# A change to a kernel

A Trainium2 kernel in Tile for eight cores. Each change is traced through the code before it is run; then its result is given, and at the end why.

## The inputs

From the reference program:

~~~python
kernel_name = 'mk_audio_tower_d1_tok_audfeat512_r4_c9ef6a'
~~~

The reference program's inputs, by name, type and shape, before any split over the cores:

~~~text
x: bfloat16 [32, 375, 128]
L0_tok_weight: bfloat16 [128, 384]
L0_tok_bias: bfloat16 [128]
L0_attn_W_qk: bfloat16 [128, 128]
L0_attn_W_v: bfloat16 [128, 128]
L0_attn_b_v: bfloat16 [128]
L0_ffn_gate_weight: bfloat16 [128, 16]
L0_ffn_w1: bfloat16 [16, 128, 128]
L0_ffn_b1: bfloat16 [16, 128]
L0_ffn_w2: bfloat16 [16, 128, 128]
L0_ffn_b2: bfloat16 [16, 128]
~~~

## The kernel

This version passes the check below. Parts that the changes do not touch are left out, as marked.

~~~python
import concourse.bass as bass
import concourse.tile as tile
from concourse import mybir
from concourse.libnrt import (
    PhysicalAddress,
    get_dma_mask_from_physical,
    logical_to_physical_core_id,
)
F32 = mybir.dt.float32
F16 = mybir.dt.float16
BF16 = mybir.dt.bfloat16
U32 = mybir.dt.uint32
# ... lines 13 to 16 left out
NB = 4
N = 373
NIN = 375
D = 128
E = 16
KC = 46
GROUPS = [[0, 1], [2, 3]]
NG = len(GROUPS)
GM = max(len(g) for g in GROUPS)
RM = GM * E
HS = 64
WHERE = {b: (g, i) for g, bs in enumerate(GROUPS) for i, b in enumerate(bs)}
LT = 96
HN = 2 * LT
NEG = -1.0e30
EPS = 1e-5
PT_ACT = ()
BIAS = {('A', 0): 12.3, ('A', 1): 13.1, ('A', 2): 2.2, ('A', 3): -8.2, ('F', 0): 18.6, ('F', 1): 13.3, ('F', 2): -11.0, ('F', 3): 15.7, ('M', 0): 14.3, ('M', 1): -5.2, ('M', 2): -3.6, ('M', 3): -14.0, ('R', 0): 0.7, ('R', 1): 4.2}
# ... lines 35 to 41 stand in the diff
FILL = True
KS = 71.9
TAX = {"DVE": 0.2}
# ... lines 45 to 74 stand in the diff
class Plan:
    def __init__(self):
        self.ops = {}
    def add(self, name, eng, cost, deps=(), fn=None, alloc=None, free=(), table=None, bias=0.0, at=0.0, fam=None):
        if not isinstance(eng, dict):
            eng = {eng: cost}
        assert name not in self.ops, name
        self.ops[name] = dict(name=name, eng=eng, deps=list(deps), fn=fn, alloc=alloc, free=list(free),
                              table=table, bias=bias, at=at, fam=fam, base=name[:-1])
    def order(self):
        names = {"P": "POOL", "D": "DVE", "A": "ACT"}
        seq = []
        for tok in ORDER_TABLE.split():
            if tok == "#":
                seq.append(("fill", "PE"))
# ... lines 90 to 93 left out
def kernel(tc, ins, outs):
    nc = tc.nc
    def full(h):
        return h[tuple(slice(None) for _ in h.shape)]
    ins = {k: full(v) for k, v in ins.items()}
    out = full(outs[0])
    x = ins["x"]
    SC = 1.0 / (D ** 0.5)
    V = {"DVE": nc.vector, "POOL": nc.gpsimd}
    with (
        tc.sbuf_pool(name="const", bufs=1) as cp,
        tc.sbuf_pool(name="keep", bufs=1) as kp,
        tc.tile_pool(name="dram", bufs=1, space=bass.MemoryType.DRAM) as dp,
        tc.psum_pool(name="p1", bufs=BANKS) as p1,
        tc.psum_pool(name="pj", bufs=1) as pj,
    ):
        junk = pj.tile([D, 512], F32, name="junkp")
        def psum(shape, dtype, name):
            return p1.tile(shape, dtype, tag="one", name=name)
        wrm = cp.tile([D, 512], BF16, name="wrm")
# ... lines 114 to 122 stand in the diff
        xin = cp.tile([125, NB, 3, D], BF16, name="xin")
        for b in range(NB):
            (nc.sync if b % 2 else nc.scalar).dma_start(out=xin[:, b], in_=x[b].rearrange("(p c) d -> p c d", c=3))
        nc.scalar.dma_start(out=bpad[0:1, :], in_=ins["L0_tok_bias"].unsqueeze(0))
        wqk = cp.tile([D, D], BF16, name="wqk")
        nc.scalar.dma_start(out=wqk[:], in_=ins["L0_attn_W_qk"])
        wv = cp.tile([D, D], BF16, name="wv")
        nc.sync.dma_start(out=wv[:], in_=ins["L0_attn_W_v"])
# ... lines 131 to 141 stand in the diff
        ones = cp.tile([D, D], BF16, name="ones")
        epsc = cp.tile([D, 1], F32, name="epsc")
        idf = cp.tile([D, D], F32, name="idf")
        idb = cp.tile([D, D], BF16, name="idb")
        idh = cp.tile([D, D], F16, name="idh")
# ... lines 147 to 152 stand in the diff
        ctmp = cp.tile([D, 384], F32, name="ctmp")
        ybuf = [cp.tile([D, 768], F16, name=f"yb{i}") for i in range(2)]
        blks = [cp.tile([D, 768], F16, name=f"blk{g}") for g in range(NG)]
        fis = [cp.tile([D, KC], F16, name=f"fi{g}") for g in range(NG)]
        ibs = [cp.tile([D, 768], F16, name=f"ib{b}") for b in range(NB)]
        iota1 = cp.tile([D, 384], F16, name="iota1")
        pcol = cp.tile([D, 3], F32, name="pcol")
        kiota = cp.tile([LT, 2, 2, RM], U32, name="kiota")
        ksign = cp.tile([LT, RM], F32, name="ksign")
        m16 = cp.tile([RM, E], F32, name="m16")
        maskE = cp.tile([D, 768], F16, name="maskE")
        selB = cp.tile([D, GM, D], F16, name="selB")
        zero = cp.tile([D, 768], F16, name="zero")
# ... lines 166 to 171 stand in the diff
        for b in range(NB):
            nc.sync.dma_start(out=ibs[b][:, 736:768], in_=zero[:, 0:32])
        keys = [kp.tile([LT, 2, 2, HS], F32, name=f"keys{g}") for g in range(NG)]
        recv = dp.tile([NB, 8, N, D], BF16, name="recv")
        wT = cp.tile([D, 3, D], BF16, name="wT")
        wvT = cp.tile([D, D], BF16, name="wvT")
        bvb = cp.tile([D, D], F32, name="bvb")
        P = Plan()
        T = {}
        def sb(name, shape, dtype):
            if name not in T:
                T[name] = kp.tile(shape, dtype, name=name)
            return T[name]
        def ps(name, shape, dtype):
            if name not in T:
                T[name] = psum(shape, dtype, name)
            return T[name]
        def f_wt(e):
            pw = ps("pw", [D, 4, D], BF16)
            for s in range(3):
                nc.tensor.transpose(pw[:, s], wtok[:, s], idb[:])
        def f_wte(e):
            nc.vector.tensor_copy(wT[:], T["pw"][:, 0:3])
        def f_wvt(e):
            nc.tensor.transpose(T["pw"][:, 3], wv[:], idb[:])
        def f_wve(e):
            nc.vector.tensor_copy(wvT[:], T["pw"][:, 3])
        P.add("wt", "PE", .17, ["idb"], f_wt, alloc="pw", at=3.1, bias=50)
        P.add("wte", "DVE", .27, ["wt"], f_wte, bias=50)
        def f_bv(e):
            nc.tensor.matmul(ps("pbv", [D, D], F32)[:], lhsT=ones[:], rhs=bvpad[:], start=True, stop=True)
        def f_bve(e):
            nc.scalar.copy(bvb[:], T["pbv"][:])
        P.add("bv", "PE", .1, ["ones"], f_bv, alloc="pbv", at=6.0)
# ... lines 206 to 219 stand in the diff
        def f(e):
            for i in range(8):
                nc.tensor.matmul(junk[:], lhsT=wrm[:, 0:D], rhs=wrm[:], start=True, stop=True)
        const("warm", "PE", 3.45, [], f, at=.45, bias=C0)
        def f(e):
            nc.vector.memset(ones[:], 1.0)
            nc.vector.memset(epsc[:], EPS)
        const("ones", "DVE", .15, [], f, at=.6, bias=C0)
        const("idz", "POOL", .14, [], lambda e: gp.memset(idf[:], 0.0), at=.95, bias=C0 + 9)
        def f(e):
            gp.affine_select(out=idf[:], in_=idf[:], compare_op=ALU.not_equal, fill=1.0, base=0,
                             pattern=[[-1, D]], channel_multiplier=1)
        const("idf", "POOL", .36, ["idz"], f, bias=C0 + 9)
        const("idb", "DVE", .14, ["idf"], lambda e: nc.vector.tensor_copy(idb[:], idf[:]), bias=C0 + 9)
        const("idh", "DVE", .14, ["idf"], lambda e: nc.vector.tensor_copy(idh[:], idf[:]), bias=C0 - 3)
        def f(e):
            nc.vector.tensor_scalar(out=nidb[:], in0=idf[:], scalar1=-1.0, scalar2=None, op0=ALU.mult)
        const("nidb", "DVE", .14, ["idf"], f, bias=C0 - 5)
        def f(e):
            for b in range(NB):
                gp.memset(xTs[b][:, NIN:387], 0.0)
        const("xz", "POOL", .16, [], f, at=.95, bias=C0 + 1)
# ... lines 242 to 248 stand in the diff
        const("di", "POOL", .5, [], f, at=.95, bias=C0)
        def f(e):
            nc.vector.tensor_scalar(out=dmat[:], in0=dtmp[:], scalar1=0.5, scalar2=None, op0=ALU.mult)
        const("dm", "DVE", .27, ["di"], f, bias=C0)
        def f(e):
            gp.affine_select(out=dmat[:, 256:384], in_=dmat[:, 256:384], compare_op=ALU.is_ge, fill=NEG,
                             base=0, pattern=[[-1, D]], channel_multiplier=1)
        const("dmat", "POOL", .25, ["dm"], f, bias=C0 - 2)
        def f(e):
            gp.iota(ctmp[:], pattern=[[-128, 3], [0, D]], base=0, channel_multiplier=1,
                    allow_small_or_imprecise_dtypes=True)
        const("ci", "POOL", .41, [], f, at=.95, bias=C0)
        def f(e):
            nc.vector.tensor_scalar(out=cmat[:], in0=ctmp[:], scalar1=0.5, scalar2=None, op0=ALU.mult)
        const("cm", "DVE", .27, ["ci"], f, bias=C0)
        def f(e):
            gp.affine_select(out=cmat[:, 0:D], in_=cmat[:, 0:D], compare_op=ALU.is_ge, fill=NEG,
                             base=0, pattern=[[1, D]], channel_multiplier=-1)
        const("cmat", "POOL", .25, ["cm"], f, bias=C0 - 2)
        def f(e):
            gp.iota(kiota[:], pattern=[[-LT, 2], [-HN, 2], [0, RM]], base=511, channel_multiplier=-1)
            gp.memset(ksign[:], 0.0)
        def f_kz(g):
            def f(e):
                gp.memset(keys[g][:], 0.0)
            return f
        for g in range(NG):
            const(f"kz{g}", "POOL", .27, [], f_kz(g), at=7.0)
        const("k1", "POOL", .26, [], f, at=6.0)
        def f(e):
            gp.affine_select(out=ksign[:], in_=ksign[:], compare_op=ALU.is_ge, fill=-1.0, base=N - 1 - 3 * LT,
                             pattern=[[0, RM]], channel_multiplier=-1)
        const("k2", "POOL", .25, ["k1"], f)
# ... lines 282 to 286 left out
        const("c1b", "DVE", .31, ["k2"], f, at=6.0)
        def f(e):
            gp.tensor_copy(m16[:], idf[0:RM, 0:E])
            for i in range(1, GM):
                gp.tensor_tensor(out=m16[:], in0=m16[:], in1=idf[0:RM, i * E:(i + 1) * E], op=ALU.add)
            gp.memset(maskE[:], 0.0)
        const("c2", "POOL", 1.1, ["idf"], f, at=6.0)
        def f(e):
            gp.tensor_copy(maskE[0:RM, 0:736].rearrange("p (e k) -> p e k", e=E),
                           m16[:].unsqueeze(2).to_broadcast([RM, E, KC]))
        const("c2b", "POOL", .75, ["c2"], f)
        const("s1c", "POOL", .25, [], lambda e: gp.memset(selB[:], 1.0), at=6.0)
        def f(e):
            gp.affine_select(out=selB[:], in_=selB[:], compare_op=ALU.is_ge, fill=0.0, base=0,
                             pattern=[[-E, GM], [0, D]], channel_multiplier=1)
        const("s2c", "POOL", .45, ["s1c"], f)
        def f(e):
            gp.affine_select(out=selB[:], in_=selB[:], compare_op=ALU.is_ge, fill=0.0, base=E - 1,
                             pattern=[[E, GM], [0, D]], channel_multiplier=-1)
        const("c3b", "POOL", .45, ["s2c"], f)
        def f(e):
            gp.iota(iota1[:], pattern=[[-1, 384]], base=511, channel_multiplier=0,
                    allow_small_or_imprecise_dtypes=True)
            gp.iota(pcol[:], pattern=[[-D, 3]], base=511, channel_multiplier=-1,
                    allow_small_or_imprecise_dtypes=True)
        const("c4", "POOL", .5, [], f, at=6.0)
        def ln(b, tag, src, dst, dep, bias):
            nm = f"{tag}{b}"
            def f_sa(e):
                st = sb("st" + nm, [D, 3, 6], F32)
# ... lines 317 to 323 stand in the diff
                st, mv = T["st" + nm], T["mv" + nm]
                for t in range(NHA if tag == "f" else 2, 3):
                    nc.vector.bn_stats(out=st[:, t], in_=T[src][:, t])
                for t in range(3):
                    nc.vector.bn_aggr(out=mv[:, t], in_=st[:, t])
            def f_l1(e):
                rs, mv = T["rs" + nm], T["mv" + nm]
                nc.scalar.activation(out=rs[:], in_=mv[:, :, 1], func=ACTF.Ln, bias=epsc[:])
            def f_l2(e):
                rs = T["rs" + nm]
                nc.scalar.activation(out=rs[:], in_=rs[:], func=ACTF.Exp, scale=-0.5)
            def f_nm(e):
                nc.vector.scalar_tensor_tensor(out=T["nm" + nm][:], in0=T["mv" + nm][:, :, 0], scalar=-1.0,
# ... lines 337 to 343 stand in the diff
                        gp.tensor_scalar(out=o, in0=i, scalar1=r, scalar2=m, op0=ALU.mult, op1=ALU.add)
                    else:
                        nc.scalar.activation(out=o, in_=i, func=ACTF.Identity, scale=r, bias=m)
                return f
            n1 = NHA if tag == "f" else 2
            P.add("sx" + nm, "DVE", .205 * n1, dep[:1], f_sa, fam=bias)
            P.add("st" + nm, "DVE", .205 * (3 - n1) + .22, ["sx" + nm] + dep[1:], f_sb, fam=bias)
            P.add("l1" + nm, "ACT", .2, ["st" + nm, "ones"], f_l1, fam=bias, table="exp")
            P.add("l2" + nm, "ACT", .12, ["l1" + nm], f_l2, fam=bias, table="exp")
            P.add("nm" + nm, "DVE", .07, ["l2" + nm], f_nm, fam=bias)
            for t in range(3):
                P.add(f"ap{nm}_{t}", {"DVE": .26, "POOL": .42, "ACT": .39}, None, ["nm" + nm], f_ap(t), fam=bias)
            return [f"ap{nm}_{t}" for t in range(3)]
        XAT = [3.6, 3.9, 4.5, 5.2]
        def batch(b):
            g, bl = WHERE[b]
            G = len(GROUPS[g])
            B = ("A", b)
            add = lambda name, eng, cost, deps, fn, **kw: P.add(
                f"{name}{b}", eng, cost, [d if d in P.ops else f"{d}{b}" for d in deps], fn, fam=kw.pop("fam", B), **kw)
            t_ = lambda n: T[f"{n}{b}"]
            s_ = lambda n, sh, dt: sb(f"{n}{b}", sh, dt)
            p_ = lambda n, sh, dt: ps(f"{n}{b}", sh, dt)
            xT, vaug = xTs[b], vaugs[b]
            def f(e):
                px = p_("px", [D, 3, 128], BF16)
                for c in range(3):
                    nc.tensor.transpose(px[:, c, 0:125], xin[:, b, c], idb[0:125, 0:125])
            add("xt", "PE", .2, ["idb"], f, alloc=f"px{b}", at=XAT[b])
            def f(e):
                nc.scalar.copy(xT[:, 0:NIN].rearrange("d (p c) -> d c p", c=3), t_("px")[:, :, 0:125])
            add("xc", "ACT", .38, ["xt"], f, free=[f"px{b}"])
            def f(e):
                pc = p_("pc", [D, 3, D], F32)
                nc.tensor.matmul(pc[:], lhsT=ones[:], rhs=bpad[:].unsqueeze(1).to_broadcast([D, 3, D]),
# ... lines 379 to 383 left out
            add("cv", "PE", .8, ["xc", "wte", "ones", "xz"], f, alloc=f"pc{b}")
            def f(e):
                h = s_("h", [D, 3, D], F32)
                nc.scalar.activation(out=h[:], in_=t_("pc")[:], func=ACTF.Relu)
            add("rl", "ACT", .38, ["cv"], f, free=[f"pc{b}"])
            def f(e):
                hv = s_("hv", [D, 3, D], F32)
                V[e].tensor_tensor(out=hv[:], in0=t_("h")[:], in1=bvb[:].unsqueeze(1).to_broadcast([D, 3, D]),
                                   op=ALU.add)
            add("hv", {"POOL": .95, "DVE": .47}, None, ["rl", "bve"], f)
            aps = ln(b, "a", f"h{b}", f"xn{b}", [f"rl{b}"], B)
            def tr(nm, src, dst, deps, B):
# ... lines 396 to 402 stand in the diff
                    i = t_("pt" + nm)[:]
                    o = d[:].rearrange("d (t p) -> d t p", t=3)
                    if e == "ACT":
                        nc.scalar.copy(o, i)
                    else:
                        nc.vector.tensor_copy(o, i)
                add("xe" + nm, {"ACT": .38, "DVE": .27}, None, ["xp" + nm], f2, free=[f"pt{nm}{b}"], fam=B)
            tr("a", "xn", "xnT", aps, B)
            def f(e):
                pq = p_("pq", [D, 384], F32)
                nc.tensor.matmul(pq[:], lhsT=wqk[:], rhs=t_("xnT")[:], start=True, stop=True)
            add("q", "PE", .2, ["xea"], f, alloc=f"pq{b}")
            def f(e):
                qT = s_("qT", [D, 384], F16)
                nc.scalar.activation(out=qT[:], in_=t_("pq")[:], func=ACTF.Copy, scale=SC)
            add("qe", "ACT", .38, ["q"], f, free=[f"pq{b}"])
# ... lines 419 to 423 left out
            add("v", "PE", .2, ["xea", "wve"], f, alloc=f"pv{b}")
            def f(e):
                if e == "ACT":
                    nc.scalar.copy(vaug[:, :, 0:D], t_("pv")[:])
                else:
                    nc.vector.tensor_copy(vaug[:, :, 0:D], t_("pv")[:])
            add("ve", {"ACT": .38, "DVE": .48}, None, ["v"], f, free=[f"pv{b}"])
            for t in range(3):
# ... lines 432 to 436 left out
                add(f"s{t}_", "PE", .066 * (t + 1), ["qe"], f, alloc=f"pS{t}_{b}")
# ... lines 438 to 444 left out
                add(f"m{t}_", "DVE", .07 + .133 * (t + 1), [f"s{t}_", "dmat"], f,
                    free=[f"pS{t}_{b}"])
            views = [[(0, 384, 0)], [(0, 256, 1), (256, 128, 2)]]
            for hf in range(2):
                def f(e, hf=hf):
                    pT = p_(f"pT{hf}_", [D, 384], F32)
                    for off, w, jt in views[hf]:
                        nc.tensor.matmul(pT[:, off:off + w], lhsT=idb[:], rhs=cmat[:, 0:w], start=(off == 0),
# ... lines 453 to 456 left out
                add(f"pt{hf}_", "PE", .39, ["qe", "cmat", "idb"], f, alloc=f"pT{hf}_{b}")
                def f(e, hf=hf):
                    for off, w, jt in views[hf]:
                        for t in range(jt, 3):
                            c0 = off + (t - jt) * D
                            nc.tensor.matmul(t_(f"pT{hf}_")[:, c0:c0 + D], lhsT=t_("mx")[:, t:t + 1].to_broadcast([D, D]),
                                             rhs=nidb[:], start=False, stop=(t == 2), skip_group_check=True)
                add(f"mm{hf}_", "PE", .2, [f"pt{hf}_", "m2_", "nidb"] + (["m0_", "m1_"] if hf == 0 else ["m1_"]), f)
                def f(e, hf=hf):
                    pr = s_(f"pr{hf}_", [D, 384], F16)
                    nc.scalar.activation(out=pr[:], in_=t_(f"pT{hf}_")[:], func=ACTF.Exp)
                add(f"ex{hf}_", "ACT", .37, [f"mm{hf}_"], f, table="exp", free=[f"pT{hf}_{b}"])
# ... lines 469 to 476 left out
            add("pv", "PE", .4, ["ex0_", "ex1_", "ve", "vz"], f, alloc=f"po{b}", fam=("F", b))
# ... lines 478 to 493 left out
            add("hb", "ACT", .26 * (3 - NHA), ["rc", "ha"], f, free=[f"po{b}"], fam=("F", b))
            def f(e):
                V[e].tensor_tensor(out=t_("hh")[:, NHA:3], in0=t_("ht")[:, NHA:3], in1=t_("hv")[:, NHA:3], op=ALU.add)
            add("h2", {"POOL": .1 + .31 * (3 - NHA), "DVE": .07 + .135 * (3 - NHA)}, None, ["hb"], f, fam=("F", b))
            aps = ln(b, "f", f"hh{b}", f"xm{b}", [f"ha{b}", f"h2{b}"], ("F", b))
            if b in SH2:
                def f(e):
                    hi = s_("hi", [D, 3, D], BF16)
                    gp.tensor_copy(hi[:], t_("hh")[:])
                add("hi", "POOL", .42, ["ha", "h2"], f, fam=("M", b))
# ... lines 504 to 512 left out
        def route(g):
            B = ("R", g)
            G = len(GROUPS[g])
            R = G * E
            A = 4 * G
# ... lines 518 to 543 left out
            def f(e):
                af = s_("af", [LT, A, E], F32)
                nc.vector.tensor_tensor(out=af[:], in0=t_("le")[:], in1=t_("lr")[:].unsqueeze(2).to_broadcast([LT, A, E]),
# ... lines 547 to 554 left out
            add("sk", "DVE", .07 + .067 * G, [f"sa{g}", "c1b", f"kz{g}"], f)
            def f(e):
                pk = ps(f"pk{g}", [2 * HS, HN], F32)
# ... lines 558 to 560 left out
            add("pk", "PE", .2, [f"sk{g}"], f, alloc=f"pk{g}")
            for r in range(6):
# ... lines 563 to 569 left out
                if r < 5:
# ... lines 571 to 574 left out
                    add(f"tr{r}_", "DVE", .27, [f"tx{r}_{g}"], f, free=([f"pk{g}"] if r == 0 else []))
            def f(e):
                oth = s_("oth", [R, KC], F32)
                nc.vector.tensor_copy(oth[:], t_("top")[HS:HS + R, 0:KC])
            add("mo", "DVE", .09, [f"tx5_{g}"], f)
            def f(e):
                vals = s_("vals", [R, KC], F32)
                nc.vector.tensor_tensor(out=vals[:], in0=t_("top")[0:R, 0:KC], in1=t_("oth")[:, ::-1], op=ALU.max)
            add("mv", "DVE", .12, [f"mo{g}"], f)
            def f(e):
                ii = s_("ii", [R, KC], U32)
# ... lines 586 to 588 left out
            def f(e):
                fg = s_("fg", [R, KC], F16)
                V[e].tensor_copy(fg[:], t_("vals")[:])
            add("mgg", {"DVE": .09, "POOL": .14}, None, [f"mv{g}"], f)
# ... lines 593 to 595 left out
            mE = maskE[0:R, 0:736].rearrange("p (e k) -> p e k", e=E)
            def f(e):
                V[e].tensor_tensor(out=blks[g][0:R, 0:736].rearrange("p (e k) -> p e k", e=E), in0=mE,
                                   in1=t_("fg")[:].unsqueeze(1).to_broadcast([R, E, KC]), op=ALU.mult)
            add("bk_", {"DVE": .46, "POOL": 1.55}, None, [f"mgg{g}", "c2b"], f)
        ORDER = []
        def moe(b):
            g, bl = WHERE[b]
            R = len(GROUPS[g]) * E
# ... lines 605 to 607 left out
            t_ = lambda n: T[f"{n}{b}"]
            s_ = lambda n, sh, dt: sb(f"{n}{b}", sh, dt)
            p_ = lambda n, sh, dt: ps(f"{n}{b}", sh, dt)
            for hf in range(2):
                def f(e, hf=hf):
                    pi = p_(f"pi{hf}_", [D, 368], F32)
                    for k in range(8):
                        r = bl * E + hf * 8 + k
                        nc.tensor.matmul(pi[:, k * KC:(k + 1) * KC], lhsT=idh[:, r:r + 1].to_broadcast([D, D]),
                                         rhs=fis[g][:], start=True, stop=True)
                add(f"pi{hf}_", "PE", .19, [f"mg{g}", "idh"], f, alloc=f"pi{hf}_{b}")
                def f(e, hf=hf):
                    nc.scalar.copy(ibs[b][:, hf * 368:(hf + 1) * 368], t_(f"pi{hf}_")[:])
                add(f"ib{hf}_", "ACT", .36, [f"pi{hf}_"], f, free=[f"pi{hf}_{b}"])
            def f(e):
                pcl = p_("pcl", [D, 2, 6], F32)
                for t in range(6):
                    nc.tensor.matmul(pcl[:, 0, t:t + 1], lhsT=ibs[b][:, t * D:(t + 1) * D], rhs=idh[:, 0:1],
# ... lines 626 to 629 left out
            add("pc_", "PE", .33, ["ib0_", "ib1_", f"bk_{g}", "c3b"], f, alloc=f"pcl{b}")
# ... lines 631 to 633 left out
            add("cl_", "DVE", .08, ["pc_"], f, free=[f"pcl{b}"])
            halves = [(0, 1), (1, 2)] if b in PHALF else [(0, 2)]
            for lo, hi in halves:
                for t in range(3):
                    def f(e, t=t, lo=lo, hi=hi):
                        s_("P", [D, 3, 736], F16)
                        nc.vector.tensor_scalar(out=t_("P")[:, t, lo * 368:hi * 368],
                                                in0=ibs[b][:, lo * 368:hi * 368], scalar1=pcol[:, t:t + 1],
                                                scalar2=None, op0=ALU.is_equal)
                    add(f"P{t}{lo}_", "DVE", .13 + .096 * (hi - lo), [f"ib{k}_" for k in range(lo, hi)] + ["c4"], f)
            PD = [[f"P{t}{(hf if b in PHALF else 0)}_" for hf in range(2)] for t in range(3)]
            for hf in range(2):
# ... lines 646 to 652 stand in the diff
                def f(e, hf=hf):
                    s_("xi", [D, E, KC], F16)
                    nc.scalar.copy(t_("xi")[:, hf * 8:(hf + 1) * 8].rearrange("p e k -> p (e k)"), t_(f"px{hf}_")[:])
# ... lines 656 to 667 stand in the diff
                                         in_=t_(f"ph{hf}_")[:].rearrange("p (e k) -> p e k", e=8),
                                         func=ACTF.Gelu_apprx_tanh)
                add(f"ge{hf}_", "ACT", .36, [f"f1{hf}_"], f, table="gelu", free=[f"ph{hf}_{b}"])
# ... lines 671 to 696 stand in the diff
                    pz = p_(f"pz{k}_", [D, hi - lo, D], F16)
                    for tt in range(lo, hi):
                        nc.tensor.transpose(pz[:, tt - lo], ybuf[b % 2][:, tt * D:(tt + 1) * D], idh[:])
# ... lines 700 to 712 stand in the diff
                    cols = t_("cols")
                    V[e].tensor_scalar(out=t_("PT")[:, tt], in0=iota1[:], scalar1=cols[:, 0, tt:tt + 1],
                                       scalar2=cols[:, 1, tt:tt + 1], op0=ALU.is_equal, op1=ALU.mult)
                if tt in PT_ACT:
                    def f(e, tt=tt):
                        pp = p_(f"pp{tt}_", [D, 3, D], F16)
                        for t in range(3):
                            nc.tensor.transpose(pp[:, t], t_("P")[:, t, tt * D:(tt + 1) * D], idh[:])
                    add(f"pp{tt}_", "PE", .18, [PD[t][hf] for t in range(3) for hf in range(2) if tt * D < (hf + 1) * 368 and (tt + 1) * D > hf * 368], f, alloc=f"pp{tt}_{b}")
                    def f(e, tt=tt):
                        s_("PT", [D, 6, 384], F16)
                        nc.scalar.activation(out=t_("PT")[:, tt], in_=t_(f"pp{tt}_")[:].rearrange("p t s -> p (t s)"),
                                             func=ACTF.Copy, scale=t_("cols")[:, 1, tt:tt + 1])
                    add(f"PT{tt}_", "ACT", .47, [f"pp{tt}_", "cl_"], f, free=[f"pp{tt}_{b}"])
                    continue
                add(f"PT{tt}_", {"DVE": .29, "POOL": 1.62}, None, ["cl_", "c4"], f)
            if b in SH2:
                def f(e):
                    pf = p_("pf", [D, 3, D], F32)
                    nc.tensor.matmul(pf[:], lhsT=idb[:], rhs=t_("hi")[:], start=True, stop=False,
                                     skip_group_check=True)
                add("sh2_", "PE", .2, ["hi"], f, alloc=f"pf{b}")
            pieces = [(0, 2), (2, 3)] if b in SPLIT else [(0, 3)]
            def scat(ts, tts):
                def f(e):
                    p_("pf", [D, 3, D], F32)
                    for t in ts:
                        for tt in tts:
                            nc.tensor.matmul(t_("pf")[:, t], lhsT=t_("PT")[:, tt, t * D:(t + 1) * D],
                                             rhs=t_("ye")[:, tt], start=(b not in SH2 and t == 0 and tt == tts[0]), stop=(t == 2 and tt == 1),
                                             skip_group_check=True)
                return f
            add("sx", "PE", .066 * 12, ["ye1_"] + (["sh2_"] if b in SH2 else []) + [f"PT{tt}_" for tt in range(2, 6)],
                scat(range(3), range(2, 6)), alloc=(None if b in SH2 else f"pf{b}"))
            for k, (lo, hi) in enumerate(pieces):
                add(f"sc{k}_", "PE", .132 * (hi - lo), ["ye0_", "sx", "PT0_", "PT1_"], scat(range(lo, hi), (0, 1)))
                def f(e, lo=lo, hi=hi):
                    s_("fin", [D, 3, D], BF16)
                    if b not in SH2:
                        nc.vector.tensor_tensor(out=t_("fin")[:, lo:hi], in0=t_("pf")[:, lo:hi], in1=t_("hh")[:, lo:hi],
                                                op=ALU.add)
                    elif e == "ACT":
                        nc.scalar.copy(t_("fin")[:, lo:hi], t_("pf")[:, lo:hi])
                    else:
                        nc.vector.tensor_copy(t_("fin")[:, lo:hi], t_("pf")[:, lo:hi])
                n = (hi - lo) * D
                add(f"fi{k}_", {"ACT": .06 + n / 1200, "DVE": .08 + n / 960} if b in SH2 else {"DVE": .08 + n / 960}, None, [f"sc{k}_"], f,
                    free=([f"pf{b}"] if hi == 3 else []))
                w = (hi - lo) / 3
                add(f"sh{k}_", "POOL", .4, [f"fi{k}_"] + ([ORDER[-1]] if ORDER else []),
                    lambda e, lo=lo, hi=hi: ship(b, lo, hi))
# ... lines 764 to 766 left out
        def ship(b, lo, hi):
            fin = T[f"fin{b}"]
# ... lines 769 to 771 left out
            r0, r1 = lo * D, min(hi * D, N)
            full_ = [(lo, min(hi, 2))] if lo < 2 else []
            def parts(dst):
                p = [(dst[a * D:z * D].rearrange("(t p) d -> p t d", p=D), fin[:, a:z]) for a, z in full_]
                if hi == 3:
                    p.append((dst[256:N], fin[0:N - 256, 2]))
                return p
            for arm in tc.SwitchCoreId([ET.Pool, ET.SP], n=128):
                rank = arm.logical % 8
                base = arm.logical - rank
                if rank == 0:
# ... lines 783 to 785 left out
                    for r in range(1, 8):
                        src = logical_to_physical_core_id(base + r, arm.node_id_4)
                        total += len(parts(recv[b, 0])) * bin(get_dma_mask_from_physical(src, arm.pa.phys)).count("1")
                    cc.wait_inc(sem, total, acquire=[recv[b, :, r0:r1]])
                    for o, src in parts(out[b]):
                        nc.sync.dma_start(out=o, in_=src)
                    ov = out.rearrange("(r b) s d -> b r s d", b=NB)[b, 1:8, r0:r1]
                    nc.sync.dma_start(out=ov.rearrange("r s d -> r (s d)"),
                                      in_=recv[b, 1:8, r0:r1].rearrange("r s d -> r (s d)"))
                else:
                    dst = logical_to_physical_core_id(base, arm.node_id_4)
                    pa = PhysicalAddress.from_phys(dst, node_id=arm.node_id_4)
                    mask = get_dma_mask_from_physical(arm.pa.phys, dst)
                    for o, src in parts(recv[b, rank]):
                        cc.remote_dma(o, src, remote_sem=sem, pid=pa.pnc, routing_id=pa.rid, dma_engine_mask=mask)
        nship = [0]
        for b in range(NB):
# ... lines 803 to 805 left out
        for b in range(NB):
            moe(b)
        with tc.collective(replica_groups=[list(range(8))], shared_outs=[recv[:]], sems=len(ORDER)) as cc:
            with tc.manual_schedule(engines={ET.PE, ET.DVE, ET.Activation, ET.Pool}):
                for name, eng in P.order():
                    if name == "fill":
                        nc.tensor.matmul(junk[:, 0:256], lhsT=wrm[:, 0:D], rhs=wrm[:, 0:256], start=True, stop=True)
                    elif P.ops[name]["fn"]:
                        P.ops[name]["fn"](eng)
~~~

## The check

Each version is built for the chip and then run in the instruction-level simulator with its race detector on. The run must end, and the outputs must be finite and agree with the reference within bounds. A version can fail by a data race, a semaphore race, a deadlock, NaN or inf, wrong values, a read of memory that it has not written, or a refusal by the build. The simulator fills memory that was never written with NaN and refuses most reads of bytes that still belong to an earlier tile. Tile gives a tile its slot at its first write; tiles of one tag take their slots in the order in which the code first writes them, while other ready work may be reordered; a deadlock over slots is found when the kernel is built.

## Change 1, to the kernel above

~~~diff
--- before.py
+++ after.py
@@ -35,7 +35,6 @@
 STAGE = {'mg': -1.2, 'PT2_': 7.8, 'tx5_': 7.5, 'sh2_': -4.2, 'tr4_': 7.3, 'apa0_': -4.0, 'ss': -7.1, 'rc': 1.4, 'pk': -15.8, 'm0_': -1.5, 'xpa': -11.6, 'h2': -5.0, 'sta': -8.3, 'sx': -8.3, 'rl': 4.1, 'ye1_': 1.0, 'apf3_': -15.2, 'sxa': -7.0, 'tx1_': 19.4, 'l2a': 3.0, 'PT1_': -5.9, 'f23_': 19.5, 'xea': -0.3, 'sh0_': 7.1, 'sh1_': 19.6, 'f24_': -4.1, 'fl1_': -22.1, 'l2f': 0.2, 'xt': -1.8, 'xpf': -11.5, 'tr1_': 11.6, 'apa1_': 15.0, 'PT3_': 3.9, 'lg': -9.2, 'f11_': 19.2, 'xi1_': 6.9, 'tr2_': -6.5, 'apf1_': -10.5, 'fi0_': 3.1, 'bk1_': 5.2, 'pt1_': -9.1, 'se': 6.7, 'tx3_': 26.3, 'cv': -13.0, 'rx1_': -17.0, 'gx00_': 0.6, 'apa2_': 5.5, 'PT5_': -5.6, 'sl': -3.4, 'PT4_': 6.5, 'PT0_': 2.7, 'nmf': -1.5, 'xef': -0.5, 'ye0_': 1.5, 'bk0_': 0.5, 've': 9.2, 'hb': -7.5, 'l1f': -3.3, 's2_': 8.0, 'ib0_': 8.4, 'tr3_': 1.1, 'mo': 5.4, 'gx10_': -1.2, 'fi1_': -7.6, 's0_': 10.2, 'hi': 9.1, 'apf2_': -5.7, 'm2_': 4.4, 'ge1_': -24.8, 'ge0_': -5.1, 'fl0_': -18.9, 'tx2_': 12.7, 'xc': 8.0, 'pv': 0.4, 'mgg': -8.5, 'pc_': -4.9, 'sr': 8.3, 'q': -8.8, 'sxf': -1.1, 'hv': 3.1, 'ex0_': 6.4, 'v': -15.3, 'ex1_': -4.9, 'rx0_': -9.4, 'sk': -2.9, 'ib1_': 9.5, 'mm1_': 3.1, 'tx4_': -1.1, 'gx12_': 3.6, 'f21_': 4.5, 'gx11_': -2.7, 'cl_': -10.1, 'gx02_': 1.7, 'gx01_': -0.1, 'xi0_': 3.1, 'mi': 19.3, 'sa': 1.0, 'f25_': 5.7, 'mv': -8.5, 'm1_': 17.9, 'sc1_': -3.1, 'P00_': 3.3, 's1_': 4.4, 'apa3_': 12.8, 'ha': -5.2, 'sm': -21.9, 'f10_': -2.9, 'sc0_': 1.8, 'pi0_': -1.0, 'l1a': -1.0, 'apf0_': 18.3, 'f20_': -3.7, 'qe': 1.0, 'P11_': 0.6, 'nma': 5.1, 'mm0_': 7.2, 'pt0_': -9.0, 'f22_': -5.5, 'tr0_': -8.4, 'P21_': 2.4, 'P10_': -0.2, 'tx0_': 2.9, 'P20_': -4.0, 'P01_': 2.4, 'pi1_': -3.5, 'stf': 11.0}
 NHA = 2
 PHALF = (2, 3)
-B2D = ()
 SH2 = (0, 1, 2, 3)
 SPLIT = (3,)
 BANKS = 7
@@ -45,30 +44,30 @@
 HOP = 0.17
 ORDER_TABLE = """
 warm ones vz di idz xz dm idf dmat nidb ci idb idh cm cmat xt0 wt xc0 xt1 wte xt2 xc1 cv0 xc2 cv1 rl0 k1 c2
-sxa0 xt3 rl1 bv wvt cv2 sta0 xc3 sxa1 kz0 bve l1a0 s1c cv3 wve hv0/P l2a0 sta1 rl2 nma0 l1a1 apa0_2/D apa0_0/A
-apa0_1/D hv2/P sxa2 l2a1 rl3 # # # # # xpa0 nma1 xea0/D apa1_2/A apa1_0/P sta2 # # # q0 apa1_1/P v0 sxa3 qe0
-hv1/P xpa1 ve0/A sta3 s0_0 s1_0 pt1_0 xea1/A m0_0 m1_0 c2b s2_0 l1a3 q1 l1a2 m2_0 v1 l2a3 l2a2 pt0_0 qe1 c4
-nma2 nma3 mm0_0 ve1/A apa3_2/D kz1 s2_1 apa3_0/D ex0_0 s0_1 hv3/P mm1_0 m2_1 s1_1 apa2_0/A pt0_1 m1_1 ex1_0
-pt1_1 k2 m0_1 apa3_1/A mm1_1 apa2_1/D apa2_2/P pv0 c1b ex1_1 s2c mm0_1 rc0 xpa2 ha0 ex0_1 xpa3 c3b xea2/A # pv1
-sxf0 hb0 q2 xea3/A rc1 v2 h20/P ha1 qe2 q3 hi0 v3 ve2/A stf0 s2_2 hb1 pt1_2 sxf1 l1f0 sh2_0 h21/P ve3/A m2_2
-s1_2 s0_2 l2f0 hi1 qe3 stf1 pt0_2 m1_2 sh2_1 l1f1 s1_3 nmf0 m0_2 l2f1 mm1_2 apf0_0/P m1_3 s0_3 mm0_2 ex1_2
-apf0_1/D s2_3 apf0_2/P pt1_3 nmf1 ex0_2 m0_3 apf1_1/P apf1_0/D xpf0 apf1_2/A m2_3 pv2 xef0/A xpf1 rc2 mm1_3
-xef1/A ha2 lg0 pt0_3 ex1_3 lg1 sxf2 mm0_3 hb2 sl0 ex0_3 h22/P sm0 # # # # pv3 hi2 se0 stf2 ss0 sh2_2 l1f2 rc3
-sr0 l2f2 sa0 nmf2 sk0 apf2_0/A apf2_1/P ha3 # # # # # pk0 apf2_2/A tx0_0 hb3 # # # xpf2 tr0_0 h23/P xef2/A
-tx1_0 sxf3 hi3 # # # # lg2 tr1_0 sh2_3 tx2_0 stf3 tr2_0 l1f3 tx3_0 l2f3 tr3_0 tx4_0 nmf3 tr4_0 apf3_1/P
-apf3_2/A tx5_0 apf3_0/A mo0 mv0 # # # # # # # # # # # # # # # # # # # # # # xpf3 mi0 mgg0/P mg0 xef3/D # pi1_0
-bk_0/D pi0_0 ib1_0 lg3 ib0_0 sl1 pi1_1 sm1 ib1_1 pc_0 P00_0 pi0_1 se1 P10_0 gx00_0 ib0_1 P20_0 gx01_0 ss1
-gx02_0 P00_1 gx10_0 P10_1 xi0_0 gx11_0 gx12_0 sr1 P20_1 gx00_1 xi1_0 gx01_1 sa1 gx02_1 cl_0 sk1 f11_0 PT1_0/P
-PT2_0/D xi0_1 pk1 PT3_0/D f10_0 tx0_1 PT4_0/D tr0_1 tx1_1 PT0_0/P # # # # gx10_1 ge1_0 gx11_1 tr1_1 gx12_1
-ge0_0 f21_0 tx2_1 xi1_1 f20_0 tr2_1 yt1_0/A f11_1 tx3_1 yt0_0/A PT5_0/P pc_1 tr3_1 ge1_1 yp0_0 tx4_1 ye0_0/A
-yp1_0 cl_1 tr4_1 f21_1 PT1_1/D ye1_0/A f10_1 tx5_1 PT3_1/P yt1_1/A PT4_1/D sx0 mo1 ge0_1 PT0_1/D mv1 PT5_1/D
-sc0_0 mi1 mgg1/D mg1 f20_1 bk_1/D PT2_1/P fi0_0/A pi1_2 yt0_1/D pi0_2 ib1_2 pi1_3 ib0_2 yp0_1 P11_2 yp1_1
-ye0_1/A P01_2 pc_2 sh0_0 P10_2 ib1_3 ye1_1/D gx10_2 gx11_2 P21_3 pi0_3 P00_2 sx1 ib0_3 P20_2 cl_2 P21_2 PT0_2/P
-PT1_2/D gx00_2 gx12_2 PT2_2/D gx01_2 P20_3 xi1_2 pc_3 PT5_2/D gx02_2 PT4_2/D f11_2 xi0_2 cl_3 P01_3 sc0_1
-PT3_2/P ge1_2 PT3_3/D f10_2 PT0_3/D fi0_1/A P00_3 f21_2 ge0_2 PT2_3/D gx10_3 P10_3 yt1_2/A gx00_3 P11_3 f20_2
-sh0_1 PT1_3/D gx11_3 PT4_3/P yt0_2/A gx12_3 gx01_3 xi1_3 gx02_3 yp1_2 xi0_3 yp0_2 f11_3 ye1_2/D ye0_2/A f10_3
-ge1_3 PT5_3/P sx2 ge0_3 sc0_2 f21_3 fi0_2/A f20_3 yt1_3/D sh0_2 yt0_3/A # # # # yp1_3 yp0_3 ye1_3/D ye0_3/A # #
-# sx3 sc0_3 sc1_3 fi0_3/A fi1_3/D sh0_3 sh1_3
+sxa0 xt3 rl1 bv cv2 sta0 xc3 sxa1 kz0 bve l1a0 wvt s1c cv3 wve hv0/P l2a0 sta1 rl2 nma0 l1a1 apa0_1/D apa0_2/A
+hv2/P apa0_0/D sxa2 l2a1 rl3 # # # # # xpa0 nma1 apa1_0/D xea0/A apa1_2/P sta2 apa1_1/A hv1/P # # # # q0 sxa3
+v0 qe0 xpa1 sta3 ve0/A hv3/P # s0_0 s1_0 xea1/D pt1_0 l1a2 l1a3 m0_0 s2_0 l2a2 m1_0 l2a3 q1 kz1 m2_0 v1 qe1 c2b
+pt0_0 nma2 nma3 ve1/A mm0_0 apa2_2/D s2_1 apa3_0/D apa3_1/A apa3_2/P s0_1 mm1_0 m2_1 pt1_1 ex0_0 apa2_0/P m0_1
+s1_1 ex1_0 k2 pt0_1 m1_1 c4 apa2_1/A pv0 c1b s2c mm1_1 rc0 xpa2 ha0 ex1_1 mm0_1 c3b xpa3 ex0_1 xea2/D hb0 w11/P
+# b20 sxf0 pv1 b2e0 h20/D b21 xea3/A rc1 v2 ha1 b2e1 q2 q3 hi0 v3 stf0 qe2 w13/P hb1 sh2_0 sxf1 s0_2 l1f0 s2_2
+h21/D ve3/A pt1_2 m2_2 l2f0 ve2/A s1_2 hi1 stf1 pt0_2 qe3 w12/P m1_2 sh2_1 l1f1 nmf0 s1_3 m0_2 l2f1 s0_3 mm1_2
+apf0_2/A apf0_0/D mm0_2 m1_3 s2_3 ex1_2 nmf1 apf0_1/P m0_3 ex0_2 pt1_3 apf1_0/D apf1_2/P apf1_1/A m2_3 xpf0 pv2
+w10/P xef0/A xpf1 rc2 mm1_3 xef1/A ha2 lg0 pt0_3 ex1_3 lg1 sxf2 mm0_3 hb2 sl0 ex0_3 h22/P sm0 # # # # pv3 hi2
+se0 stf2 ss0 sh2_2 l1f2 rc3 sr0 l2f2 sa0 nmf2 sk0 apf2_1/A apf2_0/P ha3 # # # # # pk0 apf2_2/P tx0_0 hb3 sxf3 #
+# # xpf2 h23/P tr0_0 xef2/A tx1_0 hi3 stf3 # # # # lg2 sh2_3 tr1_0 l1f3 tx2_0 l2f3 tr2_0 tx3_0 tr3_0 tx4_0 nmf3
+tr4_0 apf3_1/A apf3_2/P tx5_0 apf3_0/A mo0 mv0 # # # # # # # # # # # # # # # # # # # # # # xpf3 mi0 mgg0/P mg0
+xef3/D # pi1_0 bk_0/D pi0_0 ib1_0 lg3 ib0_0 sl1 pi1_1 sm1 ib1_1 pc_0 P00_0 pi0_1 se1 P10_0 gx00_0 ib0_1 P20_0
+gx01_0 ss1 gx02_0 P00_1 gx10_0 P10_1 xi0_0 gx11_0 gx12_0 P20_1 gx00_1 xi1_0 sr1 gx01_1 cl_0 sa1 gx02_1 PT0_0/P
+PT1_0/D f11_0 xi0_1 f10_0 sk1 PT2_0/D # pk1 PT5_0/D tx0_1 PT4_0/D tr0_1 ge1_0 PT3_0/D # # # # # # # gx10_1
+ge0_0 tx1_1 gx11_1 f21_0 tr1_1 f20_0 yt1_0/A gx12_1 tx2_1 yt0_0/A tr2_1 pc_1 xi1_1 yp0_0 tx3_1 ye0_0 f11_1
+tr3_1 yp1_0 ge1_1 cl_1 tx4_1 PT2_1/P f10_1 PT3_1/D f21_1 ge0_1 ye1_0 yt1_1/A tr4_1 # # f20_1 PT4_1/D sx0
+yt0_1/A tx5_1 PT5_1/D PT1_1/P sc0_0 mo1 mv1 yp1_1 mi1 mgg1/D fi0_0/A mg1 yp0_1 ye1_1 pi1_2 pi0_2 ye0_1 ib1_2
+sx1 sh0_0 ib0_2 bk_1/P P11_2 P01_2 pi1_3 P10_2 pi0_3 P00_2 ib1_3 gx10_2 P20_2 gx11_2 ib0_3 gx00_2 P21_2 gx01_2
+P21_3 gx02_2 PT0_1/P P20_3 gx12_2 P00_3 xi0_2 pc_2 P11_3 pc_3 xi1_2 P01_3 cl_2 f10_2 P10_3 f11_2 PT2_2/D ge0_2
+gx10_3 PT1_2/D gx11_3 PT4_2/P ge1_2 gx12_3 PT0_2/D f20_2 xi1_3 PT5_2/D sc0_1 cl_3 yt0_2/A PT3_2/D f21_2 gx00_3
+fi0_1/D yt1_2/A gx01_3 gx02_3 PT3_3/D yp0_2 yp1_2 sh0_1 xi0_3 PT4_3/D f11_3 ye1_2 f10_3 ge1_3 PT0_3/D sx2 ge0_3
+PT2_3/D ye0_2 PT1_3/D sc0_2 PT5_3/D f21_3 fi0_2/A f20_3 yt0_3/D yt1_3/A sh0_2 # # # # yp1_3 yp0_3 ye1_3 ye0_3 #
+# # sx3 sc0_3 sc1_3 fi0_3/A fi1_3/D sh0_3 sh1_3
 """
 def input_shard_spec():
     return {"x": (("core_a", "core_b", "hbm"), None, None)}
@@ -114,9 +113,8 @@
         nc.vector.memset(wrm[:], 0.0)
         bpad = cp.tile([D, D], BF16, name="bpad")
         bvpad = cp.tile([D, D], BF16, name="bvpad")
-        b1pad = cp.tile([D, D], BF16, name="b1pad")
         b2pad = cp.tile([D, D], BF16, name="b2pad")
-        for t in (bpad, bvpad, b1pad, b2pad):
+        for t in (bpad, bvpad, b2pad):
             nc.vector.memset(t[:], 0.0)
         wtok = cp.tile([D, 3, D], BF16, name="wtok")
         nc.sync.dma_start(out=wtok[:], in_=ins["L0_tok_weight"].rearrange("o (s f) -> o s f", s=3))
@@ -131,11 +129,14 @@
         nc.sync.dma_start(out=bvpad[0:1, :], in_=ins["L0_attn_b_v"].unsqueeze(0))
         gw = cp.tile([D, E], BF16, name="gw")
         nc.sync.dma_start(out=gw[:], in_=ins["L0_ffn_gate_weight"])
-        w1 = cp.tile([D, E, D], BF16, name="w1")
-        nc.sync.dma_start(out=w1[:], in_=ins["L0_ffn_w1"].rearrange("e d h -> d e h"))
+        w1s = cp.tile([D, E, D], BF16, name="w1s")
+        nc.sync.dma_start(out=w1s[0:D - 1], in_=ins["L0_ffn_w1"][:, 1:D, :].rearrange("e d h -> d e h"))
+        nc.sync.dma_start(out=w1s[D - 1:D], in_=ins["L0_ffn_b1"].unsqueeze(0))
+        w1z = cp.tile([D, E, D], BF16, name="w1z")
+        nc.sync.dma_start(out=w1z[0:D - 1], in_=ins["L0_ffn_w1"][:, 0, :].unsqueeze(0).to_broadcast([D - 1, E, D]))
+        w1 = cp.tile([D, E, D], F16, name="w1")
         w2 = cp.tile([D, E, D], BF16, name="w2")
         nc.sync.dma_start(out=w2[:], in_=ins["L0_ffn_w2"].rearrange("e h d -> h e d"))
-        nc.sync.dma_start(out=b1pad[0:E, :], in_=ins["L0_ffn_b1"])
         nc.sync.dma_start(out=b2pad[0:E, :], in_=ins["L0_ffn_b2"])
         nc.scalar.preload_act_table_set("natural_log_exp_and_others")
         gp = nc.gpsimd
@@ -147,6 +148,7 @@
         nidb = cp.tile([D, D], BF16, name="nidb")
         xTs = [kp.tile([D, 387], BF16, name=f"xT{b}") for b in range(NB)]
         vaugs = [kp.tile([D, 3, D + 1], F16, name=f"vaug{b}") for b in range(NB)]
+        xms = [kp.tile([D, 3, D + 2], F16, name=f"xm{b}") for b in range(NB)]
         dmat = cp.tile([D, 384], BF16, name="dmat")
         dtmp = cp.tile([D, 384], F32, name="dtmp")
         cmat = cp.tile([D, 384], BF16, name="cmat")
@@ -166,6 +168,7 @@
         nc.gpsimd.memset(zero[:], 0.0)
         for i in range(2):
             nc.sync.dma_start(out=ybuf[i][:, 736:768], in_=zero[:, 0:32])
+        nc.sync.dma_start(out=w1z[D - 1], in_=zero[0:E, 0:D].bitcast(BF16))
         for g in range(NG):
             nc.sync.dma_start(out=blks[g][:], in_=zero[:])
             nc.sync.dma_start(out=fis[g][:], in_=zero[:, 0:KC])
@@ -206,14 +209,22 @@
         P.add("bve", "ACT", .17, ["bv"], f_bve, free=["pbv"])
         P.add("wvt", "PE", .06, ["wt"], f_wvt, at=5.0)
         P.add("wve", "DVE", .2, ["wvt", "wte"], f_wve, free=["pw"])
-        if B2D:
-            b2T = cp.tile([D, E], F32, name="b2T")
-            def f_b2(e):
-                nc.tensor.matmul(ps("pb2", [D, E], F32)[:], lhsT=b2pad[:], rhs=idb[:, 0:E], start=True, stop=True)
-            def f_b2e(e):
-                nc.vector.tensor_copy(b2T[:], T["pb2"][:])
-            P.add("b2", "PE", .07, ["idb"], f_b2, alloc="pb2", at=20.0)
-            P.add("b2e", "DVE", .09, ["b2"], f_b2e, free=["pb2"])
+        for q in range(4):
+            def f_w1(e, q=q):
+                r = slice(q * 4, q * 4 + 4)
+                V[e].tensor_tensor(out=w1[:, r], in0=w1s[:, r], in1=w1z[:, r], op=ALU.subtract)
+            P.add(f"w1{q}", {"POOL": 1.25, "DVE": .33}, None, [], f_w1, at=16.0)
+        b2s = cp.tile([D, 6, D], F16, name="b2s")
+        for k, (lo, hi) in enumerate([(0, 2), (2, 6)]):
+            def f_b2(e, k=k, lo=lo, hi=hi):
+                pb = ps(f"pb2{k}", [D, hi - lo, D], F32)
+                for tt in range(lo, hi):
+                    nc.tensor.matmul(pb[:, tt - lo], lhsT=maskE[:, tt * D:(tt + 1) * D], rhs=b2pad[:],
+                                     start=True, stop=True)
+            def f_b2e(e, k=k, lo=lo, hi=hi):
+                nc.scalar.copy(b2s[:, lo:hi], T[f"pb2{k}"][:])
+            P.add(f"b2{k}", "PE", .066 * (hi - lo), ["c2b"], f_b2, alloc=f"pb2{k}", at=16.0)
+            P.add(f"b2e{k}", "ACT", .06 + (hi - lo) * D / 1200, [f"b2{k}"], f_b2e, free=[f"pb2{k}"])
         C0 = 100.0
         def const(name, eng, cost, deps, fn, **kw):
             P.add(name, eng, cost, deps, fn, **kw)
@@ -242,7 +253,8 @@
         def f(e):
             for b in range(NB):
                 gp.memset(vaugs[b][:, :, D:D + 1], 1.0)
-        const("vz", "POOL", .13, [], f, at=.95, bias=C0 - 1)
+                gp.memset(xms[b][:, :, D:D + 1], 1.0)
+        const("vz", "POOL", .26, [], f, at=.95, bias=C0 - 1)
         def f(e):
             gp.iota(dtmp[:], pattern=[[1, 384]], base=-256, channel_multiplier=0,
                     allow_small_or_imprecise_dtypes=True)
@@ -317,7 +329,8 @@
                 sb("mv" + nm, [D, 3, 2], F32)
                 sb("rs" + nm, [D, 3], F32)
                 sb("nm" + nm, [D, 3], F32)
-                sb(dst, [D, 3, D], F16)
+                if dst not in T:
+                    T[dst] = xms[b] if tag == "f" else kp.tile([D, 3, D], F16, name=dst)
                 for t in range(NHA if tag == "f" else 2):
                     nc.vector.bn_stats(out=st[:, t], in_=T[src][:, t])
             def f_sb(e):
@@ -337,7 +350,7 @@
                                                in1=T["rs" + nm][:], op0=ALU.mult, op1=ALU.mult)
             def f_ap(t):
                 def f(e):
-                    o, i, r, m = T[dst][:, t], T[src][:, t], T["rs" + nm][:, t:t + 1], T["nm" + nm][:, t:t + 1]
+                    o, i, r, m = T[dst][:, t, 0:D], T[src][:, t], T["rs" + nm][:, t:t + 1], T["nm" + nm][:, t:t + 1]
                     if e == "DVE":
                         nc.vector.tensor_scalar(out=o, in0=i, scalar1=r, scalar2=m, op0=ALU.mult, op1=ALU.add)
                     elif e == "POOL":
@@ -396,7 +409,7 @@
                 def f(e):
                     pt = p_("pt" + nm, [D, 3, D], F16)
                     for t in range(3):
-                        nc.tensor.transpose(pt[:, t], T[f"{src}{b}"][:, t], idh[:])
+                        nc.tensor.transpose(pt[:, t], T[f"{src}{b}"][:, t, 0:D], idh[:])
                 add("xp" + nm, "PE", .2, deps + ["idh"], f, alloc=f"pt{nm}{b}", fam=B)
                 def f2(e):
                     d = s_(dst, [D, 384], F16)
@@ -646,7 +659,7 @@
                 for t in range(3):
                     def f(e, hf=hf, t=t):
                         p_(f"px{hf}_", [D, 368], F32)
-                        nc.tensor.matmul(t_(f"px{hf}_")[:], lhsT=t_("xm")[:, t],
+                        nc.tensor.matmul(t_(f"px{hf}_")[:], lhsT=t_("xm")[:, t, 1:D + 1],
                                          rhs=t_("P")[:, t, hf * 368:(hf + 1) * 368], start=(t == 0), stop=(t == 2))
                     add(f"gx{hf}{t}_", "PE", .19, [PD[t][hf]] + ([f"gx{hf}{t-1}_"] if t else []), f,
                         alloc=(f"px{hf}_{b}" if t == 0 else None))
@@ -656,12 +669,10 @@
                 add(f"xi{hf}_", "ACT", .36, [f"gx{hf}2_"], f, free=[f"px{hf}_{b}"])
                 def f(e, hf=hf):
                     ph = p_(f"ph{hf}_", [D, 368], F32)
-                    nc.tensor.matmul(ph[:], lhsT=b1pad[:], rhs=maskE[:, hf * 368:(hf + 1) * 368],
-                                     start=True, stop=False)
                     for k in range(8):
                         nc.tensor.matmul(ph[:, k * KC:(k + 1) * KC], lhsT=w1[:, hf * 8 + k],
-                                         rhs=t_("xi")[:, hf * 8 + k], start=False, stop=(k == 7))
-                add(f"f1{hf}_", "PE", .38, [f"xi{hf}_"], f, alloc=f"ph{hf}_{b}")
+                                         rhs=t_("xi")[:, hf * 8 + k], start=True, stop=True)
+                add(f"f1{hf}_", "PE", .19, [f"xi{hf}_", f"w1{2 * hf}", f"w1{2 * hf + 1}"], f, alloc=f"ph{hf}_{b}")
                 def f(e, hf=hf):
                     hp = s_("hp", [D, E, KC], F16)
                     nc.scalar.activation(out=hp[:, hf * 8:(hf + 1) * 8],
@@ -671,26 +682,18 @@
             for hf in range(2):
                 def f(e, hf=hf):
                     py = p_(f"py{hf}_", [D, 368], F32)
-                    if b not in B2D:
-                        nc.tensor.matmul(py[:], lhsT=b2pad[:], rhs=maskE[:, hf * 368:(hf + 1) * 368],
-                                         start=True, stop=False)
                     for k in range(8):
                         nc.tensor.matmul(py[:, k * KC:(k + 1) * KC], lhsT=w2[:, hf * 8 + k],
-                                         rhs=t_("hp")[:, hf * 8 + k], start=(b in B2D), stop=(b in B2D or k == 7))
-                add(f"f2{hf}_", "PE", .19 if b in B2D else .38, [f"ge{hf}_"], f, alloc=f"py{hf}_{b}")
+                                         rhs=t_("hp")[:, hf * 8 + k], start=True, stop=True)
+                add(f"f2{hf}_", "PE", .19, [f"ge{hf}_"], f, alloc=f"py{hf}_{b}")
                 def f(e, hf=hf):
                     o, i = ybuf[b % 2][:, hf * 368:(hf + 1) * 368], t_(f"py{hf}_")[:]
-                    if b in B2D:
-                        nc.vector.tensor_tensor(out=o.rearrange("p (e k) -> p e k", e=8),
-                                                in0=i.rearrange("p (e k) -> p e k", e=8),
-                                                in1=b2T[:, hf * 8:(hf + 1) * 8].unsqueeze(2).to_broadcast([D, 8, KC]),
-                                                op=ALU.add)
-                    elif e == "ACT":
+                    if e == "ACT":
                         nc.scalar.copy(o, i)
                     else:
                         nc.vector.tensor_copy(o, i)
-                add(f"yt{hf}_", {"DVE": .45} if b in B2D else {"ACT": .36, "DVE": .45}, None,
-                    [f"f2{hf}_"] + (["b2e"] if b in B2D else []) + ([f"yp{1-hf}_{b-2}"] if b >= 2 else [])
+                add(f"yt{hf}_", {"ACT": .36, "DVE": .45}, None,
+                    [f"f2{hf}_"] + ([f"yp{1-hf}_{b-2}"] if b >= 2 else [])
                     + ([f"yp{hf}_{b-2}"] if b >= 2 else []), f, free=[f"py{hf}_{b}"])
             for k, (lo, hi) in enumerate([(0, 2), (2, 6)]):
                 def f(e, k=k, lo=lo, hi=hi):
@@ -700,13 +703,9 @@
                 add(f"yp{k}_", "PE", .066 * (hi - lo), ["yt0_", "idh"] + (["yt1_"] if k else []), f, alloc=f"pz{k}_{b}")
                 def f(e, k=k, lo=lo, hi=hi):
                     s_("ye", [D, 6, D], F16)
-                    if e == "ACT":
-                        nc.scalar.copy(t_("ye")[:, lo:hi], t_(f"pz{k}_")[:])
-                    else:
-                        nc.vector.tensor_copy(t_("ye")[:, lo:hi], t_(f"pz{k}_")[:])
+                    nc.vector.tensor_tensor(out=t_("ye")[:, lo:hi], in0=t_(f"pz{k}_")[:], in1=b2s[:, lo:hi], op=ALU.add)
                 n = (hi - lo) * D
-                add(f"ye{k}_", {"ACT": .06 + n / 1200, "DVE": .08 + n / 1920}, None,
-                    [f"yp{k}_"], f, free=[f"pz{k}_{b}"])
+                add(f"ye{k}_", "DVE", .08 + n / 1920, [f"yp{k}_", f"b2e{k}"], f, free=[f"pz{k}_{b}"])
             for tt in range(6):
                 def f(e, tt=tt):
                     s_("PT", [D, 6, 384], F16)
~~~

### Trace

1. Hunks in order.
- `B2D` goes, and `ORDER_TABLE` is replaced, with new tokens `w10`..`w13`, `b20`, `b21`, `b2e0`, `b2e1`.
- `b1pad` goes.
- `w1` becomes an F16 result of two staging tiles, `w1s` and `w1z`.
- `xms[b]`, [D,3,130] F16, are added.
- A DMA writes `w1z[D - 1]` from `zero`.
- Ops `w1q`, `b2k` and `b2ek` are added, with PSUM tiles `pb20` and `pb21` in tag "one" and SBUF tile `b2s`.
- `vz` also fills column D of the `xms` tiles.
- `ln` uses `xms[b]` for tag "f", and `ap` and `tr` slice `0:D`.
- `gx` reads `1:D + 1`; `f1` and `f2` lose their bias matmuls; `ye` becomes a DVE add.

2. Is the algebra of `f1` kept? `ap` writes (h-mean)*rstd with no gain or shift, so each token's 128 features sum to zero up to rounding. Hence x0 = -(x1+...+x127), and the sum of x_d*w_d equals the sum over d=1..127 of x_d*(w_d-w_0). `lhsT=t_("xm")[:, t, 1:D + 1]` gives 128 columns: features 1..127, then column 128. Row 0 of `xi` is feature 1 and meets `w1s[0]` = w1[1] minus `w1z[0]` = w1[0]. Row 126 is feature 127 and meets w1[127]. Row 127 is column 128, which is 1.0, and meets b1 minus zero. P is a one-hot over tokens, so that row gives exactly 1 after the three accumulated `gx` matmuls. F16 rounding of x leaves a sum error of about 0.003 times w_0, which is small. The values agree.

3. Who writes `xms` before the reads? `vz` loops over b=0..3: `gp.memset(xms[b][:, :, D:D + 1], 1.0)`, third in the table. `ap` fills 0:128 for t=0,1,2 on all partitions. Column 129 is never written and never read. The transposes use `[:, t, 0:D]`, hence 128 by 128. The stationary read starts 2 bytes into the row; the Trainium skill's SBUF page allows any start at a multiple of the element size. The name `xm{b}` is no longer made by `sb`, and `T[dst]` is set in `sxf`, ahead of every user. This closes.

4. Are `w1s` and `w1z` fully written? `w1s[0:127]` comes from `[:, 1:D, :]`, with shape [127,16,128] on both sides. `w1s[D - 1:D]` takes b1 as [1,16,128]. `w1z[0:127]` takes a [16,128] DRAM row broadcast over partitions; a DMA source may repeat. Row 127 comes from `out=w1z[D - 1], in_=zero[0:E, 0:D].bitcast(BF16)`. F16 and BF16 are both 2 bytes, so the source stays [16,128]. The integer index drops dim 0, so the destination is [16,128] in one partition, with steps 128 and 1.

5. Is that indexing hazardous? The SBUF rule takes the partition from dim 0; here the leading printed step is 128 elements inside a row of 2048. If the builder read that as a partition step, the bytes would go astray and row 127 of `w1z` would stay NaN. The element offset 127*2048, with runs inside that row, names exactly the intended bytes. Integer indexing of a partition is ordinary tile syntax (a first row taken as `tile[0, :]`). The Trainium skill does not say how the builder lowers it. The printed lines show no fault, but this stays the weakest point. `zero` is memset just above it on Pool, and Tile orders the DMA after that write.

6. `w1q`: four slices `[q*4, q*4+4)`, the last 12..16, cover all sixteen experts. Both inputs start at partition 0, are SBUF BF16, and the output is F16 with no accumulation; that is legal on Pool. Does each come before use? `w11`, `w13`, `w12` and `w10` all stand before `xef0`; the first `f11_0` comes much later. This closes by position and by the tracked read after write.

7. `b2s`: `lhsT=maskE[:, tt*128:(tt+1)*128]` for tt=0, 1, then 2..5. Slot s gets b2pad[e(s)], since maskE rows 0..31 hold p%16==e and rows 16..31 meet zero rows of `b2pad`. Columns 736..767 are zero, so slots 96..127 of tt=5 get 0. `pb20` is 1 KiB and `pb21` is 2 KiB, one bank. Each matmul has `start=True, stop=True` on its own columns. Clearing the bank's bits does not hurt finished data, by the Trainium skill's PSUM page. `c2b` precedes `b20`, and `b2e0` and `b2e1` precede every `ye`.

8. `ye`: `in0=t_(f"pz{k}_")[:]` is F16 PSUM, `in1=b2s[:, lo:hi]` is SBUF; only one input is from PSUM, and the output is SBUF. Shapes are [D,2,D] and [D,4,D]. Bias is added after the transpose and, as before, before the gate scaling in `PT`.

9. `f1` and `f2` now use `start=True, stop=True` for each k on columns k*46..k*46+45. Nothing accumulates across k, and 8*46=368 covers the read range. No stale columns remain.

10. Could the new order deadlock the 7 PSUM slots? Live counts are taken along the table.
- Start: `xt0` 1, `wt` 2, `xt2` 3, `cv2` 4 (pw, px3, pbv, pc2), `bve` 2, `wve` leaves 2, `rl3` 0.
- Around the new tiles: after `hb0` 1 (pta3), `b20` 2, `pv1` 3, `b2e0` 2, `b21` 3, `b2e1` 2 after `v2`.
- Middle: `v3` 5, `s2_2` 6, `pt1_2` 6, `pt0_2` 6, `s0_3` 6, `s2_3` 6.
- From `pi1_0` to `gx12_0` the order of tokens matches the old table; the frees of `lg` lie in lines left out, so those counts are not formed.
- `gx00_1`: pf0..3, pcl0, px1_0, px0_1 = 7; `xi1_0` 6, `cl_0` 5, `f11_0` 6, `xi0_1` 5, `f10_0` 6, `pk1` 7, `tr0_1` 6, `ge1_0` 5, `gx10_1` 6, `ge0_0` 5, `f21_0` 6, `f20_0` 7, then `yt1_0` and `yt0_0` 5.
- `yp1_0` 7, `ge1_1` 6, `cl_1` 5, `f10_1` 6, `f21_1` 7, `ge0_1` 6, `ye1_0` 5.
- End: `pi0_2` 6, `pc_3` 6, `gx10_3` 6, `f20_2` 6, falling after that.

No printed count exceeds 7.

11. Producers before consumers. Batch 2: `P11 P01` before `gx10 gx11`, `P21` before `gx12`, `P20` before `gx02`. Batch 3: `P20_3`, `P00_3`, `P01_3` and `P10_3` all before their `gx`. `PT0_1` precedes `sc0_1`; `PT5_3` follows `sx2` and precedes `sx3`. `pc_1` belongs to group 0 and needs `bk_0`. `bk_1` precedes `pc_2`. `yt0_2` follows `yp1_0`, so `ybuf[0]` is free. Ships go in the order 0,1,2,3,3. `wvt` now after `l1a0` changes nothing, since `wve` follows `wvt`.

12. Space: about 8 KiB for the staging tiles, 1.5 KiB for `b2s`, a few bytes for `xms`, less `b1pad`. The growth is small beside 208 KiB. The removed names `b1pad` and `b2T` have no printed reader left.

13. Weighing: the algebra, shapes, order and slots close. The riskiest new access is `w1z[D - 1]`, closed by its matching [16,128] source shape and the tracked memset of `zero`; should it fail, a refusal or NaN would come first. A pass is expected.

Verdict before the run: it passes the check (chance of passing: 80 in 100).

### Result

The version was refused by the build.

~~~text
ValueError: I-185: neuron-cc cannot compile the DMA traced at kernel.py:198. Its destination access pattern on w1z_135 is [[128, 16], [1, 128]] ([step, count] in elements, after Bass reshaped it to match the other side), starting at element 260096. Dim 0 has a step of 128, but dim 0 on SB visits partitions, which are 2048 elements apart in this tensor. To stay inside one partition, make that partition dim 0 with a count of 1 and put the steps in later dims, for example tile[p : p + 1, :].rearrange("o (a b) -> o a b", b=...). To visit several partitions, step a multiple of 2048 elements, or issue one DMA for each step of dim 0.
~~~

## Trying a fix

Step 5 raised this access but cleared it. The message places the destination on w1z_135 at element 260096, which is 127 * 2048, partition 127. In `out=w1z[D - 1]` the integer index drops dim 0, so the pattern [[128, 16], [1, 128]] leads with the expert step of 128, while the partitions of [D, E, D] lie 2048 elements apart. That added line is the fault. The repair tried here keeps partition 127 as dim 0 with count 1. Its source `zero[0:E, 0:D]` spans sixteen partitions, and the source is changed too: an `unsqueeze(0)` would put partition steps in a later dim. One row of `zero` holds 768 elements, six experts, so three writes cover sixteen. The `w1s[D - 1:D]` line already keeps dim 0.

~~~diff
--- before.py
+++ after.py
@@ -169,5 +169,7 @@
         for i in range(2):
             nc.sync.dma_start(out=ybuf[i][:, 736:768], in_=zero[:, 0:32])
-        nc.sync.dma_start(out=w1z[D - 1], in_=zero[0:E, 0:D].bitcast(BF16))
+        for lo, hi in ((0, 6), (6, 12), (12, E)):
+            nc.sync.dma_start(out=w1z[D - 1:D, lo:hi],
+                              in_=zero[0:1, 0:(hi - lo) * D].bitcast(BF16).rearrange("o (e h) -> o e h", h=D))
         for g in range(NG):
             nc.sync.dma_start(out=blks[g][:], in_=zero[:])
~~~

Each destination keeps dim 0 with count 1, and each source is one row of `zero` with 768, 768 and 512 elements, shaped [1, 6, 128] twice and [1, 4, 128]. The three pieces write all 2048 elements of partition 127 exactly once, so no NaN is left there. No tile or byte is added. What remains is a hidden second fault: the PSUM slot order, the numeric bounds of the folded weights, or another refusal, none of which the run has reached. Chance of passing: 84 in 100.

The patched version passed the check.

The run confirms that three writes with partition 127 as a dim 0 of count 1 build, and that outputs, races and PSUM slots pass the check; the patched version was not run on a chip. For the check, the patch cures the fault. The whole change stays. It gives up the single DMA for three. No other printed SBUF destination has this slip.

## Why change 1 failed

The deciding rule is that dim 0 of an SBUF access pattern alone visits partitions; equal [16, 128] shapes on both sides do not satisfy it. The Trainium skill's DMA page says that the DGE takes the partition from dim 0 only, and its SBUF page gives the same rule for compute operands. Before the change, the printed DMAs into SBUF kept the partition dim as a slice, as `b1pad[0:E, :]` and `ybuf[i][:, 736:768]` do.

On a chip. The build refuses this version, so no program exists and nothing reaches a chip.

The trace in hindsight. Step 5 went wrong. It asked the right question about `w1z[D - 1]` and closed it with "Integer indexing of a partition is ordinary tile syntax", reasoning from flat element offsets that "127*2048, with runs inside that row, names exactly the intended bytes". Step 4 had already written down the deciding fact, "steps 128 and 1" with dim 0 dropped, but its conclusion that the destination is "in one partition" was the same flat reading. Taking 128 as the step of dim 0, which visits partitions and so has to step whole rows of 2048, would have shown the fault. The line with `w1s[D - 1:D]`, whose source takes `unsqueeze(0)`, shows a destination that keeps dim 0. The example `tile[0, :]` leaves a single free dimension and says nothing about a leading step of 128 with count 16.

Step 5 also left the question to how the builder lowers the pattern, although the Trainium skill's pages on dim 0 already make the pattern wrong. Step 13 then closed the access by its matching shape, which does not test the partition step.

To carry over. When the SBUF side of a DMA is indexed or reshaped so that the partition dim may no longer lead, as with a bare integer on the partition axis, write out the pattern and check that dim 0 has a count of 1 or a step of a whole number of partition rows, and that no later dim steps partitions. A slice of length one keeps the partition as dim 0.
